# A change to a kernel

A Trainium2 kernel in raw Bass. Each change is traced through the code before it is run; then its result is given, and at the end why.

## The inputs

From the reference program:

~~~python
kernel_name = 'mk_pixart_seq_d4_seqx_r8_6cc8f3'
~~~

The reference program's inputs, by name, type and shape:

~~~text
x: float32 [32, 100, 128]
cond_1024: float32 [32, 128]
ctx_1024: float32 [32, 1444, 128]
L0_xcond_W_mod: float32 [128, 768]
L0_xcond_b_mod: float32 [768]
L0_xcond_W_qkv: float32 [128, 384]
L0_xcond_b_qkv: float32 [384]
L0_xcond_W_proj: float32 [128, 128]
L0_xcond_b_proj: float32 [128]
L0_xcond_W_qc: float32 [128, 128]
L0_xcond_b_qc: float32 [128]
L0_xcond_W_kvc: float32 [128, 256]
L0_xcond_b_kvc: float32 [256]
L0_xcond_W_cproj: float32 [128, 128]
L0_xcond_b_cproj: float32 [128]
L0_xcond_W_mlp1: float32 [128, 512]
L0_xcond_b_mlp1: float32 [512]
L0_xcond_W_mlp2: float32 [512, 128]
L0_xcond_b_mlp2: float32 [128]
L1_xcond_ln1_g: float32 [128]
L1_xcond_ln1_b: float32 [128]
L1_xcond_aff1_w: float32 [128, 256]
L1_xcond_aff1_b: float32 [256]
L1_xcond_ln2_g: float32 [128]
L1_xcond_ln2_b: float32 [128]
L1_xcond_aff2_w: float32 [128, 256]
L1_xcond_aff2_b: float32 [256]
L1_xcond_sa_qw: float32 [128, 128]
L1_xcond_sa_qb: float32 [128]
L1_xcond_sa_kw: float32 [128, 128]
L1_xcond_sa_kb: float32 [128]
L1_xcond_sa_vw: float32 [128, 128]
L1_xcond_sa_vb: float32 [128]
L1_xcond_sa_ow: float32 [128, 128]
L1_xcond_sa_ob: float32 [128]
L1_xcond_ca_qw: float32 [128, 128]
L1_xcond_ca_qb: float32 [128]
L1_xcond_ca_kw: float32 [128, 128]
L1_xcond_ca_kb: float32 [128]
L1_xcond_ca_vw: float32 [128, 128]
L1_xcond_ca_vb: float32 [128]
L1_xcond_ca_ow: float32 [128, 128]
L1_xcond_ca_ob: float32 [128]
L1_xcond_ffn_w1: float32 [128, 512]
L1_xcond_ffn_b1: float32 [512]
L1_xcond_ffn_w2: float32 [512, 128]
L1_xcond_ffn_b2: float32 [128]
L2_xcond_ln_gamma: float32 [128]
L2_xcond_ln_beta: float32 [128]
L2_xcond_Wq: float32 [128, 128]
L2_xcond_Wk: float32 [128, 128]
L2_xcond_Wv: float32 [128, 128]
L2_xcond_router_W: float32 [384, 3]
L2_xcond_router_b: float32 [3]
L2_xcond_e_w1: float32 [3, 384, 256]
L2_xcond_e_b1: float32 [3, 256]
L2_xcond_e_w2: float32 [3, 256, 128]
L2_xcond_e_b2: float32 [3, 128]
L2_xcond_gate_w1: float32 [384, 128]
L2_xcond_gate_b1: float32 [128]
L2_xcond_gate_w2: float32 [128, 128]
L2_xcond_gate_b2: float32 [128]
L2_xcond_out_w: float32 [128, 128]
L2_xcond_out_b: float32 [128]
L3_xcond_adaln_w: float32 [128, 768]
L3_xcond_adaln_b: float32 [768]
L3_xcond_qkv_w: float32 [128, 384]
L3_xcond_qkv_b: float32 [384]
L3_xcond_sa_proj_w: float32 [128, 128]
L3_xcond_sa_proj_b: float32 [128]
L3_xcond_q_w: float32 [128, 128]
L3_xcond_q_b: float32 [128]
L3_xcond_kv_w: float32 [128, 256]
L3_xcond_kv_b: float32 [256]
L3_xcond_ca_proj_w: float32 [128, 128]
L3_xcond_ca_proj_b: float32 [128]
L3_xcond_fc1_w: float32 [128, 512]
L3_xcond_fc1_b: float32 [512]
L3_xcond_fc2_w: float32 [512, 128]
L3_xcond_fc2_b: float32 [128]
~~~

## The kernel

This version passes the check below. Parts that the changes do not touch are left out, as marked.

~~~python
import concourse.bass as bass
from concourse import mybir
from contextlib import ExitStack
F32 = mybir.dt.float32
BF16 = mybir.dt.bfloat16
ACT = mybir.ActivationFunctionType
ALU = mybir.AluOpType
AX = mybir.AxisListType
P = 128
B = 32
N = 100
S = 1444
T = B * N
HEADS = 16
HD = P // HEADS
CH = 4 * N
# ... lines 17 to 19 left out
PAIRS = HEADS // 2
# ... lines 21 to 26 left out
VW = HD + 1
SCALE = float(HD) ** -0.5
UNROLL = 4
LAG = 3
# ... lines 31 to 34 left out
CROWS = HD * len(SLOT_K)
# ... lines 36 to 39 left out
def wait(eng, sem, value):
    if isinstance(value, int) and value <= 0:
        return
    eng.wait_ge(sem, value)
class Batch:
    def __init__(self, i, off, lag):
        self.i, self.off, self.lag = i, off, lag
        self.b, self.s, self.r = i * lag + off, off % lag, i + off // lag
    def prev(self):
        return Batch(self.i, self.off - 1, self.lag)
def tok(buf, c, n=CH):
    return buf[:, bass.ds(c * n, n)]
def bank(g, c):
    return g.ps[:, bass.ds(c * BANK, CH)]
# ... lines 54 to 65 left out
        for k, (w, src) in enumerate(zip(weights, sources)):
            ins = g.nc.tensor.matmul(bank(g, c), w, src(c), start=(k == 0), stop=(k == len(weights) - 1))
        ins.then_inc(full, 1)
def dve_center(g, dve, src, xc, mean_full, centered):
    for c in chunks(dve):
        dve.wait_ge(mean_full, c + 1)
        g.nc.vector.tensor_tensor(tok(xc, c), tok(src, c), bank(g, c), ALU.subtract).then_inc(centered, 1)
# ... lines 73 to 88 left out
def pool_normalize(g, pool, xc, sq, rstd_ready, normed):
    for c in chunks(pool):
        pool.wait_ge(rstd_ready, c + 1)
        g.nc.gpsimd.tensor_tensor(tok(xc, c), tok(xc, c), tok(sq, c), ALU.mult).then_inc(normed, 1)
def dve_modulate(g, dve, xn, mul, add, normed, modulated):
    for c in chunks(dve):
        dve.wait_ge(normed, c + 1)
        for b in batches_of(c):
            g.nc.vector.tensor_scalar(tok(xn, b, N), tok(xn, b, N), mul[:, bass.ds(b, 1)], add[:, bass.ds(b, 1)],
                                      ALU.mult, ALU.add).then_inc(modulated, 1)
def act_split(g, act, f, parts, f_ready, high, rest, middle):
    for c in chunks(act):
        act.wait_ge(f_ready, c + 1)
        g.nc.scalar.activation(parts[:, 0, bass.ds(c * CH, CH)], tok(f, c), ACT.Copy).then_inc(high, 1)
    for c in chunks(act):
        act.wait_ge(rest, c + 1)
        g.nc.scalar.activation(parts[:, 1, bass.ds(c * CH, CH)], tok(f, c), ACT.Copy).then_inc(middle, 1)
def pool_split(g, pool, f, parts, high, rest, middle, low):
    for c in chunks(pool):
        pool.wait_ge(high, c + 1)
        g.nc.gpsimd.tensor_tensor(tok(f, c), tok(f, c), parts[:, 0, bass.ds(c * CH, CH)],
                                  ALU.subtract).then_inc(rest, 1)
    for c in chunks(pool):
        pool.wait_ge(middle, c + 1)
        g.nc.gpsimd.tensor_tensor(parts[:, 2, bass.ds(c * CH, CH)], tok(f, c),
                                  parts[:, 1, bass.ds(c * CH, CH)], ALU.subtract).then_inc(low, 1)
def sp_parts_out(g, sp, parts, dram, low, stored):
    for c in chunks(sp):
        sp.wait_ge(low, c + 1)
        sp.dma_start(dram[:, :, bass.ds(c * CH, CH)], parts[:, :, bass.ds(c * CH, CH)]).then_inc(stored, 16)
    sp.wait_ge(stored, 16 * NCH)
def sp_queries_out(g, sp, parts, low, stored):
    per = CH // N
# ... lines 122 to 143 left out
def setup_phase(g, x, cond):
    nc = g.nc
    with ExitStack() as st:
# ... lines 147 to 152 left out
        with nc.Block() as block:
# ... lines 154 to 176 left out
            def _(dve):
# ... lines 178 to 180 left out
                nc.vector.tensor_scalar(g.csilu[:, :], g.csilu[:, :], 0.5, 0.5, ALU.mult, ALU.add).then_inc(ccopied, 1)
                dve.wait_ge(ccopied, 2)
                nc.vector.tensor_tensor(g.csilu[:, :], g.csilu[:, :], g.condT[:, :], ALU.mult).then_inc(ccopied, 1)
# ... lines 184 to 220 left out
def permute_phase(g, sb, weights, biases):
    nc = g.nc
    perm, wq, wk, b2 = sb("perm", [P, P]), sb("perm_wq", [P, P]), sb("perm_wk", [P, P]), sb("perm_b", [P, 2])
    out = lambda t: t[:, :].rearrange("p (e d j) -> p e d j", e=2, d=HD)
    src = lambda w: w.rearrange("p (e j d) -> p e d j", e=2, d=HD)
# ... lines 226 to 242 left out
def l1_mod_phase(g, pairs):
    nc = g.nc
    with ExitStack() as st:
        sem = Sems(g, st)
        done = sem("mod_folded")
        with nc.Block() as block:
            @block.vector
            def _(dve):
                n = 0
                for gamma, beta, ln_g, ln_b in pairs:
                    nc.vector.scalar_tensor_tensor(out=beta, in0=gamma, scalar=ln_b, in1=beta,
                                                   op0=ALU.mult, op1=ALU.add).then_inc(done, 1)
                    n += 1
                    dve.wait_ge(done, n)
                    nc.vector.tensor_scalar(gamma, gamma, ln_g, None, ALU.mult).then_inc(done, 1)
                    n += 1
def project_phase(g, src, xn, eps, mod, projections, residual=None, norm=True, attn=None):
    nc = g.nc
    with ExitStack() as st:
# ... lines 262 to 282 left out
        with nc.Block() as block:
# ... lines 284 to 296 left out
            def _(dve):
# ... lines 298 to 305 left out
                for i, (w, bias, dram, scale) in enumerate(projections):
                    for c in chunks(dve):
# ... lines 308 to 310 left out
                        nc.vector.tensor_scalar(tok(sq, c), bank(g, c), bias, scale, ALU.add,
                                                ALU.mult).then_inc(f_ready[i], 1)
# ... lines 313 to 342 left out
def pe_attention_close(g, pe, attn, A):
    pe_linear(g, pe, [attn["w"]], [lambda c: tok(g.oT, c)], A.o_ready, 1, None, A.full)
def dve_attention_close(g, dve, attn, A):
    nc = g.nc
    for c in chunks(dve):
        nc.vector.reciprocal(tok(g.den, c), tok(g.den, c)).then_inc(A.recip, 1)
# ... lines 349 to 353 left out
    else:
        for c in chunks(dve):
            dve.wait_ge(A.bank_read, c + 1)
            for b in batches_of(c):
                nc.vector.scalar_tensor_tensor(out=tok(g.xT, b, N), in0=tok(g.den, b, N),
                                               scalar=attn["gate"][:, bass.ds(b, 1)], in1=tok(g.xT, b, N),
                                               op0=ALU.mult, op1=ALU.add).then_inc(A.gated, 1)
def pool_attention_close(g, pool, A):
    for c in chunks(pool):
        pool.wait_ge(A.recip, c + 1)
        g.nc.gpsimd.tensor_tensor(tok(g.oT, c), tok(g.oT, c), tok(g.den, c), ALU.mult).then_inc(A.divided, 1)
def act_attention_close(g, act, attn, A):
    for c in chunks(act):
        act.wait_ge(A.divided, c + 1)
        g.nc.scalar.activation(tok(g.oT, c), tok(g.oT, c), ACT.Identity, bias=attn["vb"]).then_inc(A.o_ready, 1)
    if attn["gate"] is None:
        return
    for c in chunks(act):
        act.wait_ge(A.full, c + 1)
        g.nc.scalar.activation(tok(g.den, c), bank(g, c), ACT.Identity, bias=attn["b"]).then_inc(A.bank_read, 1)
def mlp_phase(g, attn, eps, mod, w1, b1, w2, b2, gelu, gate):
    nc = g.nc
    with ExitStack() as st:
# ... lines 377 to 380 left out
        hidden = [g.oT, g.den, sq, h2]
# ... lines 382 to 388 left out
        with nc.Block() as block:
# ... lines 390 to 401 left out
            def _(dve):
# ... lines 403 to 412 left out
                else:
                    for c in chunks(dve):
                        dve.wait_ge(y_read, c + 1)
                        for b in batches_of(c):
                            nc.vector.scalar_tensor_tensor(out=tok(g.xT, b, N), in0=tok(xn, b, N),
                                                           scalar=gate[:, bass.ds(b, 1)], in1=tok(g.xT, b, N),
                                                           op0=ALU.mult, op1=ALU.add).then_inc(x_done, 1)
            @block.gpsimd
            def _(pool):
                pool_attention_close(g, pool, A)
                pool_normalize(g, pool, xn, sq, rstd_ready, normed)
            @block.scalar
            def _(act):
                act_attention_close(g, act, attn, A)
                act_square(g, act, xn, sq, centered, squared)
                act_std(g, act, sq, var_read, std_ready)
                for m in range(4):
                    for c in chunks(act):
                        act.wait_ge(h_full[m], c + 1)
                        if m == 0:
                            act.wait_ge(modulated, B)
                        nc.scalar.activation(tok(hidden[m], c), bank(g, c), gelu,
                                             bias=b1[:, m:m + 1]).then_inc(h_ready[m], 1)
                if gate is not None:
                    for c in chunks(act):
                        act.wait_ge(y_full, c + 1)
                        nc.scalar.activation(tok(xn, c), bank(g, c), ACT.Identity, bias=b2).then_inc(y_read, 1)
def self_attention_phase(g, wv, xn):
    nc, ps = g.nc, g.ps
# ... lines 442 to 448 stand in the diff
    with ExitStack() as st:
        sem = Sems(g, st)
        sb = lambda name, shape, dt=F32: st.enter_context(nc.sbuf_tensor(f"{name}_{g.serial}", shape, dt))
        qextra = sb("qextra", [ROWS, PAIRS, 2 * CH], BF16)
        queries = [g.kst[1], g.kst[2], qextra]
        keys = g.kst[0]
        vals = [sb(f"vals{s}", [N, GB, HEADS, VW]) for s in range(LAG)]
        xb = [sb(f"xb{s}", [P, CH]) for s in range(LAG)]
# ... lines 457 to 463 stand in the diff
        v_full, v_read = sem("values_full"), sem("values_read")
        q_loaded, k_loaded, neg_loaded, o_moved = slots("q_loaded"), slots("k_loaded"), slots("negmax_loaded"), slots("o_moved")
        m_full, m_read, neg_steps = sem("max_full"), sem("max_read"), sem("negmax_steps")
        st_full, exp_done, pv_done, o_read = sem("scores_full"), sem("exp_done"), sem("pv_done"), sem("o_read")
        SET_UP = len(O_BANKS) + LAG
# ... lines 469 to 475 stand in the diff
            ins.then_inc(v_full, 1)
        def pe_max(k, t):
            b, s, r = k.b, k.s, k.r
# ... lines 479 to 485 stand in the diff
            for i in range(4):
                h = 4 * (t % 4) + i
                o = M_BANK + BANK * (t % 2) + N * i
                q0, k0 = CH * (h % 2) + N * bb, CH * s + N * bb
                ins = nc.tensor.matmul(ps[0:N, o:o + N], queries[s][0:SROWS, h // 2, q0:q0 + N],
# ... lines 491 to 497 stand in the diff
        def pe_scores(k, n):
            b, s, r = k.b, k.s, k.r
            bb, hf = n // 2, n % 2
            if n == 0:
                wait(g.pe, neg_loaded[s], 16 * MROWS * (r + 1))
            else:
                wait(g.pe, exp_done, H * b + n - 1)
            k0 = CH * s + N * bb
            for jj in range(4):
                o = ST_BANK + (2 * hf + jj // 2) * BANK + 2 * N * (jj % 2)
                both = queries[s][0:ROWS, 4 * hf + jj, 0:2 * CH].rearrange("p (e n) -> p e n", e=2)[:, :, N * bb:N * bb + N]
                ins = nc.tensor.matmul(ps[0:N, o:o + 2 * N].rearrange("p (e n) -> p e n", e=2),
                                       keys[0:ROWS, 4 * hf + jj, k0:k0 + N], both, start=True, stop=True)
            ins.then_inc(st_full, 1)
        def pe_values(k, n):
            b, s, r = k.b, k.s, k.r
            bb, hf = n // 2, n % 2
            if hf == 0:
                wait(g.pe, o_read, GB * b + bb - 1)
            if n == 0:
                wait(g.pe, v_read, b + 1)
            wait(g.pe, exp_done, H * b + n + 1)
            for i in range(8):
                h = 8 * hf + i
                q = 32 * (h % 4)
                o = O_BANKS[bb % 2] + N * (h // 4)
                ins = nc.tensor.matmul(ps[q:q + VW, o:o + N], vals[s][:, bb, h, :], probs[hf][0:N, N * i:N * i + N],
                                       start=(hf == 0 and i < 4), stop=True, skip_group_check=True)
            ins.then_inc(pv_done, 1)
        def pe_group(k3, k2=None):
            done = 0
            for n in range(H):
                pe_scores(k3, n)
                if k2 is not None:
                    for t in range(done, tiles_by(n)):
                        pe_max(k2, t)
                    done = tiles_by(n)
                if n:
                    pe_values(k3, n - 1)
                if k2 is not None and n == TURN_M:
                    pe_turn_max(k2)
                    pe_tokens_values(k2)
            pe_values(k3, H - 1)
        def act_values(k):
            wait(g.act, v_full, k.b + 1)
            nc.scalar.activation(vals[k.s][:, :, :, 0:HD],
# ... lines 544 to 549 stand in the diff
                wait(g.act, pv_done, H * k3.b + max(n - 1, 0))
                src = ps[0:N, (2 * hf) * BANK:(2 * hf + 2) * BANK].rearrange("p (k n) -> p k n", k=2)[:, :, 0:CH]
# ... lines 552 to 557 stand in the diff
            nc.vector.tensor_reduce(maxima[:, t // 4, c:c + 4], ps[0:N, at:at + CH].rearrange("p (h k) -> p h k", h=4),
# ... lines 559 to 577 stand in the diff
            nc.vector.tensor_copy(osb[k.s][:, :, bb, :], ps[:, o:o + CH].rearrange("p (a n) -> p a n", n=N)).then_inc(o_read, 1)
        def dve_group(k3, k2=None):
            if k3 is None:
                for t in range(MT):
                    dve_max(k2, t)
                dve_negmax(k2)
                return
            done = 0
            for n in range(H):
                if k2 is not None:
                    for t in range(done, tiles_by(n)):
                        dve_max(k2, t)
                    done = tiles_by(n)
                if n % 2 == 0 and n:
                    dve_out(k3, n // 2 - 1)
                if k2 is not None and n == TURN_M:
                    dve_negmax(k2)
            dve_out(k3, GB - 1)
        def pool_tokens(k):
            wait(g.pool, v_full, k.b - LAG + 1)
            nc.gpsimd.tensor_tensor(xb[k.s][:, :], tok(xn, k.b), g.zero[:, 0:1].to_broadcast([P, CH]), ALU.add).then_inc(tokens_ready, 1)
        def sp_stacks(k):
            b, s, r, sp = k.b, k.s, k.r, g.sp
            wait(sp, st_full, H * (b - LAG + 1))
            for slot, part in enumerate(Q_PARTS):
                for e in range(2):
                    src = g.qscr[:, part, bass.ds(b * CH, CH)].rearrange("(j q) n -> q j n", q=16)[8 * e:8 * e + 8]
                    at = 16 * slot + 8 * e
                    sp.dma_start(queries[s][at:at + 8, :, CH * e:CH * e + CH], src).then_inc(q_loaded[s], 16)
            for slot, part in enumerate(K_PARTS):
                src = g.kall[:, part, bass.ds(b * CH, CH)].rearrange("(j q) n -> q j n", q=16)
                sp.dma_start(keys[16 * slot:16 * slot + 16, :, CH * s:CH * s + CH], src).then_inc(k_loaded[s], 16)
        def sp_negmax(k):
            s, sp = k.s, g.sp
            wait(sp, neg_steps, 4 * k.b + 4)
            for e in range(2):
# ... lines 614 to 635 stand in the diff
        with nc.Block() as block:
            @block.tensor
            def _(pe):
                g.pe = pe
                pe.wait_ge(set_up, SET_UP)
                for t in range(MT):
                    pe_max(known(0), t)
                pe_turn_max(known(0))
                pe_tokens_values(known(0))
                pe_group(known(0), known(1))
                for i in range(loops):
                    for u in range(1, LAG + 1):
                        pe_group(at(i, u), at(i, u + 1))
                pe_group(known(G - 1))
            @block.scalar
            def _(act):
                g.act = act
                act.wait_ge(set_up, SET_UP)
                act_values(known(0))
                act_group(known(0), known(1))
                for i in range(loops):
# ... lines 657 to 662 stand in the diff
                nc.vector.memset(qextra[:, :, :], 0.0).then_inc(cleared, 1)
                for o in O_BANKS:
                    nc.vector.memset(ps[:, o:o + CH], 0.0).then_inc(set_up, 1)
                for s in range(LAG):
                    nc.vector.memset(vals[s][:, :, :, HD:VW], 1.0).then_inc(set_up, 1)
                dve_group(None, known(0))
                dve_group(known(0), known(1))
                for i in range(loops):
                    for u in range(1, LAG + 1):
                        dve_group(at(i, u), at(i, u + 1))
                dve_group(known(G - 1))
            @block.gpsimd
            def _(pool):
                g.pool = pool
                for b in range(LAG):
                    pool_tokens(known(b))
                for b in range(LAG, G):
                    pool_tokens(known(b))
            @block.sync
            def _(sp):
                g.sp = sp
                sp_stacks(known(0))
                sp_stacks(known(1))
                sp_negmax(known(0))
                sp.wait_ge(cleared, 1)
                for b in range(G):
                    if b == 1:
                        for i in range(loops - 1):
                            for u in range(1, LAG + 1):
                                sp_group(at(i, u), at(i, u + 1), at(i, u + 2))
# ... lines 693 to 699 stand in the diff
        self.b = i * lag + u
    def k(self, ahead):
        u = self.u + ahead
        if not self.looped and not 0 <= u < B:
            return None
        return Batch(self.i, u, self.lag)
def ring_tables(kt_tiles, skips):
    place, at = {}, 0
    order = []
    for kt, tiles in enumerate(kt_tiles):
        for tile in tiles:
            if tile in skips:
                at += 1
            place[tile] = at
            order.append(tile)
            at += 1
    assert at % 3 == 0
    older = {}
    for tile in order:
        same = [t for t in order if place[t] % 3 == place[tile] % 3]
        i = same.index(tile)
        older[tile] = [(t, 0) for t in reversed(same[:i])] + [(t, -1) for t in reversed(same)]
    return place, older
def cross_attention_phase(g, wk, kb, wv, normed):
    nc, ps = g.nc, g.ps
    kts = KTS
    KT = len(kts)
    H2 = 2 * KT
    widths, starts = [482, 482, 480], [0, 482, 964]
    MT = HEADS * 3
# ... lines 730 to 743 left out
    with ExitStack() as st:
        sem = Sems(g, st)
        sb = lambda name, shape, dt=F32: st.enter_context(nc.sbuf_tensor(f"{name}_{g.serial}", shape, dt))
        vals = [sb(f"vals{s}", [P, KT, HEADS, VW]) for s in range(LAG)]
        probs = [[sb(f"probs{i}{hf}", [P, 8 * N]) for hf in range(2)] for i in range(2)]
        spare = sb("spare", [1, 2])
        osb = [sb(f"osb{s}", [P, CH]) for s in range(LAG)]
        maxima = sb("maxima", [N, MT])
        rowmax = sb("rowmax", [N, HEADS])
        nparts = sb("nparts", [HEADS, 3, N], BF16)
# ... lines 754 to 761 left out
        slots = lambda name: [sem(f"{name}{s}") for s in range(LAG)]
        ctx_loaded, ctx_ready = slots("ctx_loaded"), sem("ctx_ready")
# ... lines 764 to 766 left out
        k_written, k_loaded = slots("k_written"), slots("k_loaded")
        qst_loaded, neg_loaded = slots("qstack_loaded"), slots("negmax_loaded")
        m_full, m_read, rowmax_ready, neg_steps = sem("max_full"), sem("max_read"), sem("rowmax_ready"), sem("negmax_steps")
        t_full = sem("turn_full")
        st_full, exp_done, pv_done = sem("scores_full"), sem("exp_done"), sem("pv_done")
        o_read, o_moved = sem("o_read"), slots("o_moved")
# ... lines 773 to 775 left out
        def slot_rows(s, e, first, n):
            return g.kscr[s].rearrange("(e r d) (j n) -> e (d j) r n", e=2, d=HD, j=PAIRS)[e, :, first:first + n]
        def max_tile(slot, x):
            return (slot.k(1), x + MAX_A) if x < MT - MAX_A else (slot.k(2), x - (MT - MAX_A))
        def prep_batch(slot, name):
            return slot.k(2) if name[0] == "V" else slot.k(3)
        def pe_ring_free(slot, tile):
            for t, back in older[tile]:
                if t == "turn":
                    k = slot.k(1 + back)
                    if k is not None:
                        wait(g.pe, neg_steps, 4 * (k.b + 1))
# ... lines 788 to 793 left out
                else:
                    k = slot.k((1 if t < MT - MAX_A else 2) + back)
                    if k is not None:
                        wait(g.pe, m_read, MT * k.b + (t + MAX_A) % MT + 1)
# ... lines 798 to 827 left out
        def pe_max(slot, x):
# ... lines 829 to 832 left out
            if t == 0:
                wait(g.pe, k_loaded[s], 16 * (r + 1))
# ... lines 835 to 841 left out
        def pe_turn_max(slot):
# ... lines 843 to 848 left out
            nc.tensor.transpose(ps[0:HEADS, at:at + N], rowmax[:, :], g.ident[0:N, 0:N]).then_inc(t_full, 1)
        def pe_scores(k, n):
            b, s, r = k.b, k.s, k.r
            kt, hf = n // 2, n % 2
            if n == 0:
                wait(g.pe, neg_loaded[s], 16 * 6 * (r + 1))
# ... lines 855 to 860 left out
        def pe_values(k, kt):
            b, s, r = k.b, k.s, k.r
            if kt == 0:
                wait(g.pe, o_read, b)
                wait(g.pe, p_read, S1 * b + PREP_INDEX["V2"] + 1)
            wait(g.pe, exp_done, H2 * b + 2 * kt + 2)
            for hf in range(2):
                for e in range(2):
                    for jj in range(4):
                        h, q = 8 * e + 4 * hf + jj, 32 * jj
                        o = O_BANK + N * (2 * e + hf)
                        ins = nc.tensor.matmul(ps[q:q + VW, o:o + N], vals[s][:, kt, h, :],
# ... lines 873 to 876 left out
        def pe_slot(slot):
            k, before = slot.k(0), slot.k(-1)
            for kt in range(KT):
# ... lines 880 to 884 left out
                if kt == 0 and before is not None:
                    pe_values(before, KT - 1)
# ... lines 887 to 894 left out
        def act_prep(slot, name):
# ... lines 896 to 912 left out
            else:
# ... lines 914 to 917 left out
                ins = nc.scalar.activation(vals[s][:, k0:k0 + full, :, 0:HD],
                                           ps[:, at:at + 128 * full].rearrange("p (k h d) -> p k h d", k=full, h=HEADS),
                                           ACT.Copy)
                if i == 2:
                    n = kts[-1]
                    ins = nc.scalar.activation(vals[s][0:n, KT - 1, :, 0:HD],
                                               ps[0:n, at + 384:at + 512].rearrange("p (h d) -> p h d", h=HEADS),
# ... lines 925 to 962 left out
        def dve_max(slot, x):
# ... lines 964 to 967 left out
            wait(dve, m_full, MT * k.b + t + 1)
# ... lines 969 to 973 left out
            nc.vector.reduce_max(maxima[:, col:col + 1], ps[0:N, at:at + widths[c]], AX.X).then_inc(m_read, 1)
        def dve_rowmax(k):
            dve = g.dve
            wait(dve, m_read, MT * (k.b + 1))
# ... lines 978 to 980 left out
        def dve_negmax(k):
            b, dve = k.b, g.dve
            at = bank_of("turn")
            top, rest = ps[0:HEADS, at:at + N], ps[0:HEADS, at + N:at + 2 * N]
            p = k.prev()
            wait(dve, t_full, b + 1)
            wait(dve, neg_loaded[p.s], 16 * 6 * (p.r + 1))
            nc.vector.tensor_scalar(nparts[:, 0, :], top, -1.0, None, ALU.mult).then_inc(neg_steps, 1)
            wait(dve, neg_steps, 4 * b + 1)
            nc.vector.scalar_tensor_tensor(out=rest, in0=top, scalar=-1.0, in1=nparts[:, 0, :],
                                           op0=ALU.mult, op1=ALU.subtract).then_inc(neg_steps, 1)
            wait(dve, neg_steps, 4 * b + 2)
            nc.vector.tensor_copy(nparts[:, 1, :], rest).then_inc(neg_steps, 1)
            wait(dve, neg_steps, 4 * b + 3)
            nc.vector.tensor_tensor(nparts[:, 2, :], rest, nparts[:, 1, :], ALU.subtract).then_inc(neg_steps, 1)
        def dve_out(k):
            wait(g.dve, pv_done, KT * (k.b + 1))
            nc.vector.tensor_copy(osb[k.s][:, :], ps[:, O_BANK:O_BANK + CH]).then_inc(o_read, 1)
        def dve_slot(slot):
            before, k1, k4 = slot.k(-1), slot.k(1), slot.k(4)
            for x in range(MT):
                dve_max(slot, x)
                if x == 2 and before is not None:
                    dve_out(before)
                if x == MT - MAX_A - 1 and k1 is not None:
# ... lines 1006 to 1008 left out
                if normed and k4 is not None:
                    if 4 <= x < 4 + KT:
                        dve_stats(k4, x - 4)
                    if x == MT - 8:
                        dve_aggregate(k4)
                    if x == MT - 3:
                        dve_ctx_rstd(k4)
        def pool_copy(out, src):
            return nc.gpsimd.tensor_tensor(out, src, g.zero[0:src.shape[0], 0:1].to_broadcast(list(src.shape)), ALU.add)
        def pool_norm(k):
# ... lines 1019 to 1022 left out
            for step, (column, op) in enumerate(((meanvar[:, :, 0:1], ALU.subtract), (rstd[:, :].unsqueeze(2), ALU.mult))):
                if step:
                    wait(pool, ctx_ready, 4 * b + 2)
                nc.gpsimd.tensor_tensor(ctok[s][:, 0:last, :], ctok[s][:, 0:last, :],
                                        column[:, 0:last, :].to_broadcast([P, last, P]), op).then_inc(ctx_ready, 1)
                nc.gpsimd.tensor_tensor(ctok[s][0:n, last, :], ctok[s][0:n, last, :],
                                        column[0:n, last, :].to_broadcast([n, P]), op).then_inc(ctx_ready, 1)
        def pool_split_keys(k):
# ... lines 1031 to 1033 left out
            p = k.prev()
# ... lines 1035 to 1037 left out
            nc.gpsimd.tensor_tensor(kf[:, :], kf[:, :], parts[:, 0, :], ALU.subtract).then_inc(split, 1)
# ... lines 1039 to 1041 left out
            nc.gpsimd.tensor_tensor(parts[:, 2, :], kf[:, :], parts[:, 1, :], ALU.subtract).then_inc(parts_ready, 1)
        def pool_slot(slot):
            k3, k4 = slot.k(3), slot.k(4)
            if k3 is not None:
                pool_split_keys(k3)
            if normed and k4 is not None:
                pool_norm(k4)
        def sp_load_ctx(k):
# ... lines 1050 to 1053 left out
            sp.dma_start(ctok[s][:, 0:full, :], g.ctx[bass.ds(b, 1), 0:128 * full, :].rearrange("a (k p) c -> p (a k) c", p=P)).then_inc(ctx_loaded[s], 16)
            sp.dma_start(ctok[s][0:kts[-1], full, :], g.ctx[bass.ds(b, 1), 128 * full:S, :].rearrange("a p c -> p (a c)")).then_inc(ctx_loaded[s], 16)
        def sp_stacks(k):
# ... lines 1057 to 1060 left out
            sp.dma_start(g.kst[s][:, :, :].rearrange("p j n -> p (j n)"), g.kscr[s]).then_inc(k_loaded[s], 16)
            for e in range(2):
                for part, (first, copies) in enumerate(Q_SLOTS):
                    for slot in range(first, first + copies):
                        at = QHALF * e + HD * slot
                        sp.dma_start(g.qst[s][at:at + HD, :, N * e:N * e + N],
                                     g.qx[bass.ds(b, 1), e, part].rearrange("a (d j) n -> (a d) j n", j=PAIRS)).then_inc(qst_loaded[s], 16)
        def sp_negmax(k):
            b, s, r = k.b, k.s, k.r
            sp = g.sp
            wait(sp, neg_steps, 4 * b + 4)
            for e in range(2):
                for part in range(3):
                    at = QHALF * e + CROWS + part
                    sp.dma_start(g.qst[s][at:at + 1, :, N * e:N * e + N], nparts[8 * e:8 * e + 8, part, :]).then_inc(neg_loaded[s], 16)
# ... lines 1076 to 1082 left out
        def sp_out(k):
            b, s, r = k.b, k.s, k.r
            sp = g.sp
            wait(sp, o_read, b + 1)
            sp.dma_start(g.oscr[s], osb[s][:, :]).then_inc(o_moved[s], 16)
            wait(sp, o_moved[s], 144 * r + 16)
            src = g.oscr[s].rearrange("(c r) (a n) -> a c r n", r=32, n=N)
            for a in range(4):
                sp.dma_start(g.oT[32 * a:32 * a + 32, bass.ds(b * N, N)], src[a, :, 0:HD, :]).then_inc(o_moved[s], 16)
                sp.dma_start(g.den[32 * a:32 * a + 32, bass.ds(b * N, N)],
                             src[a, :, HD:HD + 1, :].to_broadcast([4, HD, N])).then_inc(o_moved[s], 16)
        def sp_slot(slot):
# ... lines 1095 to 1098 left out
            if slot.k(-1) is not None:
                sp_out(slot.k(-1))
# ... lines 1101 to 1105 left out
        known = lambda b: Slot(0, b, LAG, False)
        looped = lambda i, u: Slot(i, u, LAG, True)
        first = known(0).k(0)
        with nc.Block() as block:
# ... lines 1110 to 1135 left out
            def _(dve):
                g.dve = dve
                nc.vector.memset(ps[:, O_BANK:O_BANK + CH], 0.0).then_inc(ones, 1)
                for s in range(LAG):
                    nc.vector.memset(vals[s][:, KT - 1, :, :], 0.0).then_inc(zeros, 1)
                    nc.vector.memset(vals[s][:, 0:KT - 1, :, HD:VW], 1.0).then_inc(ones, 1)
                    dve.wait_ge(zeros, s + 1)
                    nc.vector.memset(vals[s][0:kts[-1], KT - 1, :, HD:VW], 1.0).then_inc(ones, 1)
# ... lines 1144 to 1175 left out
            def _(sp):
# ... lines 1177 to 1194 left out
                sp_out(known(B - 1).k(0))
                for s in range(LAG):
                    sp.wait_ge(o_moved[s], 144 * len(range(s, B, LAG)))
def l2_query_phase(g, nx, u, gamma, beta, eps, wq, wkT):
    nc = g.nc
    with ExitStack() as st:
# ... lines 1201 to 1206 left out
        with nc.Block() as block:
# ... lines 1208 to 1214 left out
            def _(dve):
# ... lines 1216 to 1218 left out
                for c in chunks(dve):
                    dve.wait_ge(normed, c + 1)
                    nc.vector.tensor_scalar(tok(nx, c), tok(nx, c), gamma, beta, ALU.mult, ALU.add).then_inc(affine, 1)
# ... lines 1222 to 1234 left out
def l2_attention_phase(g, u):
    nc, ps = g.nc, g.ps
# ... lines 1237 to 1239 left out
    with ExitStack() as st:
        sem = Sems(g, st)
        sb = lambda name, shape, dt=F32: st.enter_context(nc.sbuf_tensor(f"{name}_{g.serial}", shape, dt))
# ... lines 1243 to 1253 left out
        def sp_load(sp, k):
            b, s, r = k.b, k.s, k.r
            wait(sp, e_full, b - LAG + 1)
            sp.dma_start(ctok[s][:, 0:full, :], g.ctx[bass.ds(b, 1), 0:128 * full, :].rearrange("a (k p) c -> p (a k) c", p=P)).then_inc(ctx_loaded[s], 16)
            sp.dma_start(ctok[s][0:kts[-1], full, :], g.ctx[bass.ds(b, 1), 128 * full:S, :].rearrange("a p c -> p (a c)")).then_inc(ctx_loaded[s], 16)
# ... lines 1259 to 1305 left out
        def dve_scores(dve, k):
# ... lines 1307 to 1311 left out
            nc.vector.tensor_scalar(nmx[s][:, :], mx[s][:, :], -1.0, None, ALU.mult).then_inc(nmx_done, 1)
        def dve_normalize_weights(dve, k):
# ... lines 1314 to 1317 left out
            nc.vector.tensor_scalar(pq[s][:, :], pq[s][:, :], inv[s][:, 0:1], None, ALU.mult).then_inc(p_norm, 1)
# ... lines 1319 to 1331 left out
        def dve_out(dve, k):
            b, s, r = k.b, k.s, k.r
            wait(dve, e_full, b + 1)
            nc.vector.tensor_copy(g.oT[:, bass.ds(b * N, N)], ps[:, E_BANK:E_BANK + N]).then_inc(e_read, 1)
        def pool_query(pool, k):
            b, s, r = k.b, k.s, k.r
            wait(pool, s_full, b - 1)
            nc.gpsimd.tensor_tensor(ub[s][:, :], u[:, bass.ds(b * N, N)], g.zero[:, 0:1].to_broadcast([P, N]), ALU.add).then_inc(u_ready, 1)
        at = lambda i, off: Batch(i, off, LAG)
        known = lambda b: Batch(0, b, LAG)
# ... lines 1342 to 1401 left out
def l2_experts_phase(g, nx, w):
    nc = g.nc
    E = 3
    with ExitStack() as st:
        sem = Sems(g, st)
        sb = lambda name: st.enter_context(nc.sbuf_tensor(f"{name}_{g.serial}", [P, T], F32))
        probs = [sb(f"router{e}") for e in range(E)]
        top, h0, h1, routed, term = sb("top"), sb("h0"), sb("h1"), sb("routed"), sb("term")
        ev = g.den
        anchor = lambda c: g.condT[:, bass.ds(c * 4, 4)].unsqueeze(2).to_broadcast([P, 4, N])
# ... lines 1412 to 1420 left out
        o_full, o_read, x_done = sem("delta_full"), sem("delta_read"), sem("x_done")
        with nc.Block() as block:
            @block.tensor
            def _(pe):
                pe_linear(g, pe, [w["wv"]], [lambda c: tok(g.oT, c)], None, 1, None, ev_full)
                free = ev_read
                for e in range(E):
                    pe_linear(g, pe, [w["router"][:, k, e:e + 1].to_broadcast([P, P]) for k in range(3)], combined,
# ... lines 1429 to 1465 left out
            def _(dve):
# ... lines 1467 to 1469 left out
                for c in chunks(dve):
                    dve.wait_ge(r_read[1], c + 1)
                    nc.vector.tensor_tensor(tok(top, c), tok(probs[0], c), tok(probs[1], c), ALU.max).then_inc(top1, 1)
                for c in chunks(dve):
                    dve.wait_ge(r_read[2], c + 1)
                    dve.wait_ge(top1, c + 1)
                    nc.vector.tensor_tensor(tok(top, c), tok(top, c), tok(probs[2], c), ALU.max).then_inc(top2, 1)
                for c in chunks(dve):
                    dve.wait_ge(top2, c + 1)
                    for e in range(E):
                        nc.vector.tensor_tensor(tok(probs[e], c), tok(probs[e], c), tok(top, c), ALU.subtract).then_inc(less, 1)
                for c in chunks(dve):
                    dve.wait_ge(exped, E * (c + 1))
                    nc.vector.tensor_tensor(tok(top, c), tok(probs[0], c), tok(probs[1], c), ALU.add).then_inc(sum1, 1)
                for c in chunks(dve):
                    dve.wait_ge(sum1, c + 1)
                    nc.vector.tensor_tensor(tok(top, c), tok(top, c), tok(probs[2], c), ALU.add).then_inc(sum2, 1)
                for c in chunks(dve):
                    dve.wait_ge(sum2, c + 1)
                    nc.vector.reciprocal(tok(top, c), tok(top, c)).then_inc(inv, 1)
                for c in chunks(dve):
                    dve.wait_ge(inv, c + 1)
                    for e in range(E):
                        nc.vector.tensor_tensor(tok(probs[e], c), tok(probs[e], c), tok(top, c), ALU.mult).then_inc(weights, 1)
                for e in range(E):
                    for c in chunks(dve):
# ... lines 1496 to 1499 left out
                        nc.vector.scalar_tensor_tensor(out=tok(routed if e == 0 else term, c), in0=bank(g, c),
                                                       scalar=w["b2"][:, e:e + 1], in1=tok(probs[e], c),
                                                       op0=ALU.add, op1=ALU.mult).then_inc(y_read[e], 1)
                for c in chunks(dve):
                    dve.wait_ge(o_full, c + 1)
                    dve.wait_ge(added[E - 1], c + 1)
                    nc.vector.scalar_tensor_tensor(out=tok(term, c), in0=bank(g, c), scalar=w["ob"], in1=tok(h1, c),
                                                   op0=ALU.add, op1=ALU.mult).then_inc(o_read, 1)
                for c in chunks(dve):
                    dve.wait_ge(o_read, c + 1)
# ... lines 1510 to 1548 left out
def transformer_layer(g, a, pre, names, eps, l1):
    nc = g.nc
    with ExitStack() as st:
        g.serial += 1
        sb = lambda name, shape: st.enter_context(nc.sbuf_tensor(f"{name}_{pre}", shape, F32))
# ... lines 1554 to 1609 left out
def router_layer(g, a):
    nc = g.nc
    get = lambda n: a[f"L2_xcond_{n}"]
    with ExitStack() as st:
        sb = lambda name, shape: st.enter_context(nc.sbuf_tensor(f"{name}_L2", shape, F32))
# ... lines 1615 to 1623 left out
        rb = load("rb", get("router_b").rearrange("(a e) -> a e", a=1).to_broadcast([P, 3]), [P, 3])
        w1 = load("ew1", get("e_w1").rearrange("e (k p) r -> p (e k) r", p=P), [P, 9, 2 * P])
        b1 = load("eb1", get("e_b1").rearrange("e (r p) -> p (e r)", p=P), [P, 6])
        w2 = load("ew2", get("e_w2").rearrange("e (k p) h -> p (e k) h", p=P), [P, 6, P])
        b2 = load("eb2", get("e_b2").rearrange("e p -> p e"), [P, 3])
        g1, gb1 = load("g1", weight(get("gate_w1")), [P, 3, P]), load("gb1", row(get("gate_b1")), [P, 1])
        g2, gb2 = load("g2", get("gate_w2"), [P, P]), load("gb2", row(get("gate_b2")), [P, 1])
        ow, ob = load("ow", get("out_w"), [P, P]), load("ob", row(get("out_b")), [P, 1])
        load_phase(g, loads, [])
        with ExitStack() as s2:
            sem = Sems(g, s2)
            turned, copied = sem("wk_turned"), sem("wk_copied")
            with nc.Block() as block:
                @block.tensor
                def _(pe):
                    nc.tensor.transpose(g.ps[:, 0:P], wk[:, :], g.ident[:, :]).then_inc(turned, 1)
                @block.vector
                def _(dve):
                    dve.wait_ge(turned, 1)
                    nc.vector.tensor_copy(wkT[:, :], g.ps[:, 0:P]).then_inc(copied, 1)
        nx = sb("nx", [P, T])
        l2_query_phase(g, nx, g.den, gamma[:, 0:1], beta[:, 0:1], 1e-5, wq[:, :], wkT[:, :])
        l2_attention_phase(g, g.den)
        l2_experts_phase(g, nx, dict(wv=wv[:, :], router=router, rb=rb, w1=w1[:].rearrange("p (e k) r -> p e k r", e=3),
                                     b1=b1, w2=w2[:].rearrange("p (e k) r -> p e k r", e=3), b2=b2, g1=g1, gb1=gb1[:, 0:1],
                                     g2=g2[:, :], gb2=gb2[:, 0:1], out=ow[:, :], ob=ob[:, 0:1]))
def program(nc, a, out, layers=(0, 1, 2, 3)):
    g = Ctx()
    g.nc, g.serial = nc, 0
    g.ctx = a["ctx_1024"]
    g.qscr = nc.dram_tensor("q_parts", (P, 3, T), BF16).ap()
# ... lines 1655 to 1661 stand in the diff
        g.ps = st.enter_context(nc.psum_tensor("ps", [P, 8 * BANK], F32))
        g.xT, g.oT, g.den = sb("xT", [P, T]), sb("oT", [P, T]), sb("den", [P, T])
        g.ident, g.meaner = sb("ident", [P, P]), sb("meaner", [P, P])
        g.eps6, g.zero = sb("eps6", [P, 1]), sb("zero", [P, 1])
        g.condT, g.csilu = sb("condT", [P, B]), sb("csilu", [P, B])
        setup_phase(g, a["x"], a["cond_1024"])
        n0 = dict(qkv="W_qkv", bqkv="b_qkv", o="W_proj", bo="b_proj", q="W_qc", bq="b_qc", kv="W_kvc", bkv="b_kvc",
                  co="W_cproj", bco="b_cproj", w1="W_mlp1", b1="b_mlp1", w2="W_mlp2", b2="b_mlp2", wmod="W_mod", bmod="b_mod")
        n3 = dict(qkv="qkv_w", bqkv="qkv_b", o="sa_proj_w", bo="sa_proj_b", q="q_w", bq="q_b", kv="kv_w", bkv="kv_b",
                  co="ca_proj_w", bco="ca_proj_b", w1="fc1_w", b1="fc1_b", w2="fc2_w", b2="fc2_b", wmod="adaln_w", bmod="adaln_b")
        if 0 in layers:
            transformer_layer(g, a, "L0", n0, 1e-6, False)
        if 1 in layers:
            transformer_layer(g, a, "L1", {}, 1e-5, True)
        if 2 in layers:
            router_layer(g, a)
        if 3 in layers:
            transformer_layer(g, a, "L3", n3, 1e-6, False)
        output_phase(g, out)
def kernel(**inputs):
    import numpy as _np
    import concourse.bacc as _bacc
    from concourse import mybir as _mybir
    from concourse.bass_utils import run_bass_kernel_spmd as _run
    nc = _bacc.Bacc("TRN2", target_bir_lowering=False, num_devices=1)
    arrays, handles = {}, {}
    for name, value in inputs.items():
        arr = _np.ascontiguousarray(value)
        arrays[f"in_{name}_dram"] = arr
        handles[name] = nc.dram_tensor(f"in_{name}_dram", arr.shape, _mybir.dt.from_np(arr.dtype), kind="ExternalInput").ap()
    out = nc.dram_tensor("out_0_dram", (B, N, P), _mybir.dt.float32, kind="ExternalOutput").ap()
# ... lines 1693 to 1695 left out
~~~

## The check

Each version is built for the chip and then run in the instruction-level simulator with its race detector on. The run must end, and the outputs must be finite and agree with the reference within bounds. A version can fail by a data race, a semaphore race, a deadlock, NaN or inf, wrong values, a read of memory that it has not written, or a refusal by the build. The simulator fills memory that was never written with NaN and refuses most reads of bytes that still belong to an earlier tile.

## Change 1, to the kernel above

~~~diff
--- before.py
+++ after.py
@@ -442,7 +442,8 @@
     GB, G = CH // N, NCH
     H = 2 * GB
     MT = GB * HEADS // 4
-    LAST_M, TURN_M = 5, 5
+    LAST_M, TURN_M = 3, 3
+    OUT_N, BACK_N = 1, 4
     LD = 16 * SLOTS
     ST_BANK, O_BANKS, M_BANK = 0, (4 * BANK, 7 * BANK), 5 * BANK
     V_BANK = M_BANK + BANK
@@ -457,7 +458,6 @@
         probs = [sb(f"probs{s}", [P, 8 * N]) for s in range(2)]
         osb = [sb(f"osb{s}", [P, HEADS // 4, GB, N]) for s in range(LAG)]
         maxima = sb("maxima", [N, GB, HEADS])
-        negmax = sb("negmax", [HEADS, CH])
         nparts = sb("nparts", [HEADS, 3, CH], BF16)
         slots = lambda name: [sem(f"{name}{s}") for s in range(LAG)]
         set_up, cleared, tokens_ready = sem("set_up"), sem("extra_stack_cleared"), sem("tokens_ready")
@@ -469,7 +469,7 @@
         tiles_by = lambda n: min(MT, -(-MT * (n + 1) // LAST_M))
         def pe_tokens_values(k):
             wait(g.pe, tokens_ready, k.b + 1)
-            wait(g.pe, m_read, (MT + 1) * k.b + MT)
+            wait(g.pe, m_read, MT * (k.b + 1))
             for bb in range(GB):
                 ins = nc.tensor.matmul(ps[0:N, V_BANK + P * bb:V_BANK + P * bb + P], xb[k.s][:, N * bb:N * bb + N],
                                        wv, start=True, stop=True)
@@ -479,7 +479,8 @@
             if t == 0:
                 wait(g.pe, k_loaded[s], LD * (r + 1))
                 wait(g.pe, q_loaded[s], 2 * LD * (r + 1))
-            wait(g.pe, m_read, (MT + 1) * b + max(t - 1, 0))
+                wait(g.pe, neg_steps, 4 * b)
+            wait(g.pe, m_read, MT * b + max(t - 1, 0))
             if t == 1:
                 wait(g.pe, v_read, b)
             bb = t // 4
@@ -491,7 +492,7 @@
                                        keys[0:SROWS, h // 2, k0:k0 + N], start=True, stop=True)
             ins.then_inc(m_full, 1)
         def pe_turn_max(k):
-            wait(g.pe, m_read, (MT + 1) * k.b + MT)
+            wait(g.pe, m_read, MT * (k.b + 1))
             for bb in range(GB):
                 ins = nc.tensor.transpose(ps[0:HEADS, M_BANK + N * bb:M_BANK + N * bb + N], maxima[:, bb, :], g.ident[0:N, 0:N])
             ins.then_inc(m_full, 1)
@@ -544,6 +545,7 @@
                                  ps[0:N, V_BANK:V_BANK + GB * P].rearrange("p (b h d) -> p b h d", b=GB, h=HEADS),
                                  ACT.Copy).then_inc(v_read, 1)
         def act_group(k3, k2=None):
+            before = Batch(0, k3.b - 1, LAG) if k3.b else None
             for n in range(H):
                 hf = n % 2
                 wait(g.act, st_full, H * k3.b + n + 1)
@@ -552,6 +554,10 @@
                 nc.scalar.activation(probs[hf][0:N, :].rearrange("p (k n) -> p k n", k=2), src, ACT.Exp).then_inc(exp_done, 1)
                 if k2 is not None and n == TURN_M + 1:
                     act_values(k2)
+                if before is not None and n == OUT_N:
+                    act_out(before)
+                if before is not None and n == BACK_N:
+                    act_back(before)
         def dve_max(k, t):
             wait(g.dve, m_full, (MT + 1) * k.b + t + 1)
             at, c = M_BANK + BANK * (t % 2), 4 * (t % 4)
@@ -559,19 +565,18 @@
                                     AX.X, ALU.max).then_inc(m_read, 1)
         def dve_negmax(k):
             b, dve = k.b, g.dve
+            top = ps[0:HEADS, M_BANK:M_BANK + CH]
+            p = k.prev()
             wait(dve, m_full, (MT + 1) * (b + 1))
-            wait(dve, neg_steps, 4 * b)
-            nc.vector.tensor_scalar(negmax[:, :], ps[0:HEADS, M_BANK:M_BANK + CH], -1.0, None, ALU.mult).then_inc(m_read, 1)
-            wait(dve, m_read, (MT + 1) * (b + 1))
-            p = k.prev()
             wait(dve, neg_loaded[p.s], 16 * MROWS * (p.r + 1))
-            nc.vector.tensor_copy(nparts[:, 0, :], negmax[:, :]).then_inc(neg_steps, 1)
+            nc.vector.tensor_scalar(nparts[:, 0, :], top, -1.0, None, ALU.mult).then_inc(neg_steps, 1)
             wait(dve, neg_steps, 4 * b + 1)
-            nc.vector.tensor_tensor(negmax[:, :], negmax[:, :], nparts[:, 0, :], ALU.subtract).then_inc(neg_steps, 1)
+            nc.vector.scalar_tensor_tensor(out=top, in0=top, scalar=-1.0, in1=nparts[:, 0, :],
+                                           op0=ALU.mult, op1=ALU.subtract).then_inc(neg_steps, 1)
             wait(dve, neg_steps, 4 * b + 2)
-            nc.vector.tensor_copy(nparts[:, 1, :], negmax[:, :]).then_inc(neg_steps, 1)
+            nc.vector.tensor_copy(nparts[:, 1, :], top).then_inc(neg_steps, 1)
             wait(dve, neg_steps, 4 * b + 3)
-            nc.vector.tensor_tensor(nparts[:, 2, :], negmax[:, :], nparts[:, 1, :], ALU.subtract).then_inc(neg_steps, 1)
+            nc.vector.tensor_tensor(nparts[:, 2, :], top, nparts[:, 1, :], ALU.subtract).then_inc(neg_steps, 1)
         def dve_out(k, bb):
             wait(g.dve, pv_done, H * k.b + 2 * bb + 2)
             o = O_BANKS[bb % 2]
@@ -614,22 +619,26 @@
                 for part in range(3):
                     at = SROWS + 3 * e + part
                     sp.dma_start(queries[s][at:at + 1, :, CH * e:CH * e + CH], nparts[e:HEADS:2, part, :]).then_inc(neg_loaded[s], 16)
-        def sp_out(k):
-            b, s, r, sp = k.b, k.s, k.r, g.sp
-            wait(sp, o_read, GB * (b + 1))
-            sp.dma_start(g.oself[s], osb[s][:, :, :, :].rearrange("p a b n -> p (a b n)")).then_inc(o_moved[s], 16)
-            wait(sp, o_moved[s], 144 * r + 16)
-            src = g.oself[s].rearrange("(c r) (a n) -> a c r n", r=32, n=CH)
-            for a in range(4):
-                sp.dma_start(g.oT[32 * a:32 * a + 32, bass.ds(b * CH, CH)], src[a, :, 0:HD, :]).then_inc(o_moved[s], 16)
-                sp.dma_start(g.den[32 * a:32 * a + 32, bass.ds(b * CH, CH)],
-                             src[a, :, HD:HD + 1, :].to_broadcast([4, HD, CH])).then_inc(o_moved[s], 16)
+        def act_out(k):
+            b, s, r, act = k.b, k.s, k.r, g.act
+            wait(act, o_read, GB * (b + 1))
+            for c in range(4):
+                q = 32 * c
+                act.dma_start(g.oself[s].rearrange("(a c d) n -> c d a n", c=4, d=HD)[c],
+                              osb[s][q:q + HD, :, :, :].rearrange("p a b n -> p a (b n)")).then_inc(o_moved[s], 16)
+                act.dma_start(g.dself[s].rearrange("(a c) n -> c a n", c=4)[c:c + 1],
+                              osb[s][q + HD:q + VW, :, :, :].rearrange("p a b n -> p a (b n)")).then_inc(o_moved[s], 16)
+        def act_back(k):
+            b, s, r, act = k.b, k.s, k.r, g.act
+            wait(act, o_moved[s], 160 * r + 128)
+            act.dma_start(g.oT[:, bass.ds(b * CH, CH)], g.oself[s]).then_inc(o_moved[s], 16)
+            act.dma_start(g.den[:, bass.ds(b * CH, CH)],
+                          g.dself[s].unsqueeze(1).to_broadcast([HEADS, HD, CH])).then_inc(o_moved[s], 16)
         def sp_group(k3, k2, k1):
             if k1 is not None:
                 sp_stacks(k1)
             if k2 is not None:
                 sp_negmax(k2)
-            sp_out(k3)
         at = lambda i, off: Batch(i, off, LAG)
         known = lambda b: Batch(0, b, LAG) if b < G else None
         loops = (G - 2) // LAG
@@ -657,6 +666,8 @@
                     for u in range(1, LAG + 1):
                         act_group(at(i, u), at(i, u + 1))
                 act_group(known(G - 1))
+                act_out(known(G - 1))
+                act_back(known(G - 1))
             @block.vector
             def _(dve):
                 g.dve = dve
@@ -693,7 +704,7 @@
                     if not 1 <= b <= LAG * (loops - 1):
                         sp_group(known(b), known(b + 1), known(b + 2))
                 for s in range(LAG):
-                    sp.wait_ge(o_moved[s], 144 * len(range(s, G, LAG)))
+                    sp.wait_ge(o_moved[s], 160 * len(range(s, G, LAG)))
 class Slot:
     def __init__(self, i, u, lag, looped):
         self.i, self.u, self.lag, self.looped = i, u, lag, looped
@@ -1655,7 +1666,8 @@
     g.kall = nc.dram_tensor("k_parts", (P, 3, T), BF16).ap()
     g.qx = nc.dram_tensor("cross_q_parts", (B, 2, PARTS, HALF, N), BF16).ap()
     g.kscr = [nc.dram_tensor(f"ctx_k_stack{s}", (P, PAIRS * S), BF16).ap() for s in range(LAG)]
-    g.oself = [nc.dram_tensor(f"o_self_sums{s}", (P, 4 * CH), F32).ap() for s in range(LAG)]
+    g.oself = [nc.dram_tensor(f"o_self_sums{s}", (P, CH), F32).ap() for s in range(LAG)]
+    g.dself = [nc.dram_tensor(f"o_self_totals{s}", (HEADS, CH), F32).ap() for s in range(LAG)]
     g.oscr = [nc.dram_tensor(f"o_sums{s}", (P, CH), F32).ap() for s in range(LAG)]
     with ExitStack() as st:
         sb = lambda name, shape: st.enter_context(nc.sbuf_tensor(name, shape, F32))
~~~

### Trace

1. The hunks, in the diff's order.
- `LAST_M, TURN_M` go 5,5 to 3,3. New `OUT_N=1`, `BACK_N=4`.
- The SBUF tensor `negmax` [16, 400] fp32 is removed.
- `pe_tokens_values`, `pe_max` and `pe_turn_max`: `m_read` counts change from MT+1 to MT per group. `pe_max` gains a `neg_steps` wait at t==0.
- `act_group`: calls to `act_out` and `act_back` for the group before.
- `dve_negmax`: works in place in PSUM `top` (M_BANK).
- `sp_out` is removed. `act_out` and `act_back` use `oself` and the new `dself` on ACT's queue, with `o_moved` at 160 per round.
- ACT tail: the two calls for group 7. SP's final wait uses 160.
- DRAM: `oself` becomes (128, 400), and `dself` is (16, 400).

2. Constants: CH=400, GB=4, G=8, H=8, MT=16, LAG=3, loops=2. `tiles_by` gives n=0: 6, n=1: 11, n=2: 16. So all 16 max tiles are issued by n=2 and the turn comes at n=3, after them, on both PE and DVE. A turn placed before its last tile would hang, and this one is not.

3. `m_read` count. Only `dve_max` increments it now, 16 per group. Tile t waits for 16b+max(t-1,0). For t=2 that is tile 0 read, the same bank. For t=15 it is 16b+14, so tile 13 is read, the same bank again. For t=0 it is 16b, all earlier tiles. The turn waits for 16(b+1), so `maxima` is complete and bank 5 has been read. `m_full` stays at 17 per group (16 tiles and one turn), which matches `(MT + 1) * k.b + t + 1`. No old count remains in the printed lines.

4. Can PE overwrite `top` (bank 5) while DVE still uses it? `top` is now read until the fourth step of group b. The next writer of bank 5 is `pe_max(b+1, 0)`, which waits for `neg_steps >= 4*(b+1)`, exactly all four steps of groups 0..b. Later tiles follow in PE order. Between the turn and that tile PE writes scores to banks 0-3, sums to banks 4 and 7, and values to bank 6 (`V_BANK = M_BANK + BANK`, 512 columns). None is bank 5. Closed by the new wait.

5. Does that wait close a cycle? In `pe_group(b, b+1)`, `pe_scores(b, 0)` has already waited for `neg_loaded[s]`, whose DMA follows `wait(sp, neg_steps, 4 * k.b + 4)`. The t==0 wait therefore asks for nothing new. For b=0 the value is 0 and `wait` skips it.

6. `dve_negmax` steps. Step 1: `nparts[0]` = bf16(-top). Step 2: top = -top - nparts0, in place. Step 3: `nparts[1]` = bf16(top). Step 4: `nparts[2]` = top - nparts1. The values equal the old ones. Each step waits for the one before through `neg_steps` 4b+1, 4b+2, 4b+3. Operands: the only PSUM input is `top`, the PSUM output is fp32, and `nparts` is SBUF, which fits the PSUM page of the Trainium skill (4-byte writes, at most one PSUM tensor input). The written bits do not matter, since the next matmul there has `start=True`.

7. Removed wait `neg_steps 4*b` on DVE: it protected `negmax`, which is gone. `nparts` is protected by `neg_loaded[p.s]` for group b-1, which follows SP's wait for all four steps of b-1. For b=0, `prev` gives r=-1 and value 0, skipped. `maxima` is rewritten by `dve_max(b+1, 0)` only after `m_full` 17(b+1)+1, past the turn's read.

8. Earlier turn and values. `pe_tokens_values` writes bank 6 after 16(b+1) reads. ACT reads it at n=4, and the next tile 1 waits for `v_read` b. `vals[s]` was last read by group k2-3, which is behind the `pv_done` counts ACT already waited for. `xb` is reused after `v_full` b-2. At n=4 ACT waits for `v_full`; PE issues it at n=3 after values 2, needing exp 2 only, plus DVE's maxima, which stand before `dve_out(0)` on DVE. PE's scores 4 need exp 3. No cycle.

9. ACT waits in `act_out`. Group b at n=1 waits for `o_read >= 4b`, the outs of group b-1. DVE issues `dve_out(b-1, 3)` at the end of that group, needing PE values 7 and exp 7 of group b-1, both before this point on ACT. `act_back` at n=4 waits for DMAs only. No hang. Group 0 has `before=None`. Calls cover 0..6 in groups 1..7, then 7 at the tail. `Batch(0, b-1, 3)` gives the same s and r as `at(i,u)`.

10. Shapes and layout. `pe_values` puts head h at partitions 32*(h%4), column block h//4. Source `osb[q:q+8]` as [8,4,400]; destination `(a c d) n -> c d a n` [c] is [8,4,400], row 32a+8c+d = 8h+d. The old path gave the same rows. The sum row q+8 goes to `dself` row 4a+c = h, [1,4,400]. With c=0..3, all 128 rows of `oself` and 16 of `dself` are written. The return copies [128,400], and broadcasts [16,8,400] into [128,400], the same form as the old [4,8,400] into 32 partitions. All fp32, so no cast on the hardware queue, as the DMA page requires.

11. `o_moved`. Eight DMAs of 16 give 128, two more give 160. The wait `160*r+128` equals everything issued on that semaphore so far, for r=0: 128, r=1: 288, r=2: 448. It can only be met when all have landed, so `oself` and `dself` are complete before the reads. SP ends on 480, 480, 320, all increments, and the next phase sees full `oT` and `den`.

12. `dve_out` has no `o_moved` wait. What stops `dve_out(k+3)` from overwriting `osb[s]` while `act_out(k)` reads it? Previously SP's blocking `sp_out` did so through later loads. Now ACT waits 160r+128 in group k+1 at n=4, so all reads of `osb` are done. Its exps for group k+3 come later, and `dve_out` waits for `pv_done` of that group. Closed by that chain.

13. Does removing `sp_out` let SP run too far? `sp_stacks(k)` still waits for `st_full` 8(k-2), the scores of k-3. `sp_negmax` waits for `neg_steps`. Query slot reuse and the `k_loaded` counts stay exact.

14. Can `act_out(k+3)` overwrite `oself[s]` before `act_back(k)` has read it? No `o_moved` wait stands before the write. The return DMAs of k and the writes of k+3 share ACT's queue, two groups of work apart. The DMA page of the Trainium skill says that on one engine's queue a later completion implies earlier reads finished, but that nothing orders the 16 engines. This does not close for the silicon in general. For this check, the version before had the identical pair on SP's queue: eight unwaited reads of `oself[s]`, then `sp_out(k+3)` writing it, with `o_moved` waited only after the write. That version was accepted, so the detector accepts this shape on one queue. A residual doubt remains, since the pair is now on ACT's queue.

15. Weighing. Counts, banks, layout and waits agree, and space shrinks. The riskiest new access is the in-place DVE write of `top` in bank 5, closed by `wait(g.pe, neg_steps, 4 * b)`. The only open point is step 14's DRAM reuse, unchanged in kind. The forecast is a pass.

Verdict before the run: it passes the check (chance of passing: 86 in 100).

### Result

The version failed with a data race.

~~~text
RaceCondition: Single-core race (core 0)
WRITE(o_self_sums0) without proper synchronization with prior op READ(o_self_sums0) that updates o_moved0_56 to 144, but this WRITE only waited on o_moved0_56 >= 128 since its last clear or decrement (8 increments before that are not counted). Both are SDMA packets (numbered per (queue, engine) ring, over the whole run, in the order their producers registered them): prior is packets on HWDGE queue of Activation (qActDynamicHW) engines 0,1,2,3,4,5,6,7,8,9,10,11,12,13,14,15 (#8 on engine 0); current is packets on HWDGE queue of Activation (qActDynamicHW) engines 0,1,2,3,4,5,6,7 (#30 on engine 0) [cut]
Prior Instruction I-2482 : ACT DMACopy wait:S[o_moved0_56]>=128 out=[dt.float32@oT_set:[[3200, 128], [1, 400]]] in=[dt.float32@o_self_sums0_set:[[400, 128], [1, 400]]] queue=qActDynamicHW mode=Copy oob_is_err=True cce_op=AluOpType.bypass single_packet=False ant_dge_precooked=True  update:S[o_moved0_56]+=16
Current Instruction I-2576 : ACT DMACopy wait:S[o_read_65]>=16 out=[dt.float32@o_self_sums0_set:[[400, 8], [12800, 4], [1, 400]]] in=[dt.float32@osb0_41_set:[[1600, 8], [400, 4], [1, 400]]] queue=qActDynamicHW mode=Copy oob_is_err=True cce_op=AluOpType.bypass single_packet=False ant_dge_precooked=True  update:S[o_moved0_56]+=16
~~~

## Trying a fix

Step 14 left this open: `act_out` for group 3 (I-2576) writes `o_self_sums0` while group 0's `act_back` read (I-2482, raising `o_moved0_56` to 144) has no completion wait; ACT waited only for 128. A repair needs 160*r before the first store, also covering `dself`.

~~~diff
--- before.py
+++ after.py
@@ -623,4 +623,5 @@
             b, s, r, act = k.b, k.s, k.r, g.act
             wait(act, o_read, GB * (b + 1))
+            wait(act, o_moved[s], 160 * r)
             for c in range(4):
                 q = 32 * c
~~~

Each earlier group of a slot adds 128 + 32, so 160*r is every increment issued before the new stores and proves both return reads finished. At r=0 it is skipped. The awaited DMAs were issued on ACT two groups earlier and need nothing later, so no cycle forms; the tail waits for 320. Counts of 160*r+128 and SP's totals stay exact. A second fault in the new DMAs could remain, but group 0's complete path has already run. Chance of passing: 91 in 100.

The patched version passed the check.

The run confirms that the pair is ordered and that no second fault was behind it; the patched version was not run on a chip. `wait(act, o_moved[s], 160 * r)` cures the fault, and the overlap of a slot's stores with its own earlier returns is given up. The forecast's "two groups earlier" fits only the tail call; in `act_group` the returns were issued three groups earlier. No other place needs mending.

## Why change 1 failed

The rule that decides is on the Trainium skill's DMA page: nothing orders DMAs across the 16 engines except a completion semaphore.

On ACT's queue the write-outs have slowest dimensions 8 and 4, so by the skill's rule they reach at most 8 engines; only the returns reach all 16. Before the change, SP's waited-for 16-row and 128-row DMAs behind the reads likely gave the order. A chip could be harmed, though the read has more than two groups of time to finish.

The trace in hindsight. Step 14 found the exact pair and cited the right rule, then closed it with "so the detector accepts this shape on one queue". The old reads and the write after them were there as described, but "the identical pair" is false: the old returns had 4-row sources, which allow at most 4 engines, and their write-out had 128 rows, while the new returns use all 16 and the new write-outs at most 8. That the old acceptance carries over to ACT's queue was assumed: what protected the old pair was never looked for.

In the passing kernel, `sp_stacks(3)` put 16-row key loads on SP's queue behind the reads of `sp_out(0)`. PE waited for them through `wait(g.pe, k_loaded[s], LD * (r + 1))`, and `dve_out` for group 3 came only after PE's work. By the skill's engine count those loads cover all 16 engines, and within a ring a later packet's write comes after an earlier packet's read. The 128-row write of `sp_out(1)`, waited for by `wait(sp, o_moved[s], 144 * r + 16)`, covers 16 engines too. Either likely protected the old pair. The printed shapes, 8 rows out and 128 rows back, showed that the move to ACT's queue lost this. Step 15 repeated the error as "unchanged in kind". For this pair the patched version no longer leans on any queue.

Step 8 also misnumbers: at n=4, `wait(g.pe, exp_done, H * b + n - 1)` needs three exps of the group, so exp 2, not exp 3. Its conclusion stands.

To carry over. When DMAs that read a reused DRAM buffer move to another issuing queue or change shape, find which later DMAs on the old queue were waited for and on how many engines. If the waited-for DMAs behind the read on its new queue do not together cover every engine of the read that moves a shared byte, and the next write does not put every shared byte behind the read within the same ring, the next write needs something else that proves the read finished, most simply a wait on the read's own completion count.
